# A change to a kernel

A Trainium2 kernel in Tile for eight cores. Each change is traced through the code before it is run; then its result is given, and at the end why.

## The inputs

From the reference program:

~~~python
kernel_name = 'mk_adj_resnorm_d2_adj_r2_7188f0'
_drawn_inputs = setup_float32
def setup_float32(seed: int=0):
    np.random.seed(seed)
    _w = jnp.asarray
    def _rec_inputs():
        import jax
        import jax.numpy as jnp
        _gk = jax.random.key(0)
        x = -0.0002037 + 1 * jax.random.normal(jax.random.fold_in(_gk, 1), (5000, 128), jnp.float32)
        _a = jax.random.bernoulli(jax.random.fold_in(_gk, 2), 0.0032, (5000, 5000))
        _a = jnp.logical_or(_a, jnp.swapaxes(_a, -1, -2))
        _a = jnp.logical_or(_a, jnp.eye(5000, dtype=bool))
        _af = _a.astype(jnp.float32)
        adj = _af
        return (x, adj)
    x, adj = _rec_inputs()
    def _L0_gnn_setup():
        import jax, jax.numpy as jnp
        import numpy as np
        N = 5000
        F = 128
        C = 16
        AL = 0.1
        EPS = 1e-12
        key = jax.random.key(0)
        k1, k2, k3, k4 = jax.random.split(key, 4)
        A = (jax.random.uniform(k1, (N, N)) > 0.99).astype(jnp.float32)
        x = jax.random.normal(k2, (N, F), dtype=jnp.float32)
        h0 = jax.random.normal(k3, (N, F), dtype=jnp.float32)
        labels = jax.random.randint(k4, (N,), 0, C)
        y = jax.nn.one_hot(labels, C, dtype=jnp.float32)
        return {'input': x, 'A': A, 'h0': h0, 'y': y}
    _L0_gnn_all = _L0_gnn_setup()
    _L0_gnn_in = {k: v for k, v in _L0_gnn_all.items() if k in ('h0', 'y')}
    del _L0_gnn_all
    def _L1_gnn_setup():
        import jax, jax.numpy as jnp
        import numpy as np
        N = 3072
        HID = 128
        T = 350
        DENSITY = 0.05
        key = jax.random.key(0)
        k1, k2, k3, k4, k5, k6 = jax.random.split(key, 6)
        h = jax.random.normal(k1, (N, HID), dtype=jnp.float32)
        a = jax.random.uniform(k2, (N, N), dtype=jnp.float32)
        mask = jax.random.uniform(k3, (N, N)) < DENSITY
        adj = jnp.where(mask, a, 0.0)
        simlar = jax.random.normal(k4, (N, N), dtype=jnp.float32)
        s = 1.0 / np.sqrt(HID)
        W_proj = jax.random.uniform(k5, (HID, HID), minval=-s, maxval=s, dtype=jnp.float32)
        b_proj = jnp.zeros((HID,), dtype=jnp.float32)
        W_gcn = jax.random.uniform(k6, (HID, HID), minval=-s, maxval=s, dtype=jnp.float32)
        b_gcn = jnp.zeros((HID,), dtype=jnp.float32)
        return {'h': h, 'adj': adj, 'simlar': simlar, 'W_proj': W_proj, 'b_proj': b_proj, 'W_gcn': W_gcn, 'b_gcn': b_gcn}
    _L1_gnn_all = _L1_gnn_setup()
    _L1_gnn_in = {k: v for k, v in _L1_gnn_all.items() if k in ('W_proj', 'b_proj', 'W_gcn', 'b_gcn')}
    del _L1_gnn_all
    return {'x': x, 'adj': adj, 'L0_gnn_h0': _L0_gnn_in['h0'], 'L0_gnn_y': _L0_gnn_in['y'], 'L1_gnn_W_proj': _L1_gnn_in['W_proj'], 'L1_gnn_b_proj': _L1_gnn_in['b_proj'], 'L1_gnn_W_gcn': _L1_gnn_in['W_gcn'], 'L1_gnn_b_gcn': _L1_gnn_in['b_gcn']}
def setup_float32(seed=0):
    import zlib
    import numpy as np
    out = dict(_drawn_inputs(seed))
    spreads = {'L1_gnn_b_proj': (0.0, 0.1), 'L1_gnn_b_gcn': (0.0, 0.1)}
    factors = {}
    for name, (base, spread) in spreads.items():
        noise = np.random.default_rng([zlib.crc32(name.encode()), seed]).standard_normal(out[name].shape)
        drawn = base * np.exp(spread * noise) if base else spread * noise
        out[name] = jnp.asarray(drawn.astype(out[name].dtype))
    for name, factor in factors.items():
        out[name] = (out[name] * factor).astype(out[name].dtype)
    return out
def setup_inputs():
    return {k: jnp.asarray(v).astype(jnp.bfloat16) for k, v in setup_float32(0).items()}
~~~

## The kernel

This version passes the check below.

~~~python
from contextlib import ExitStack
import numpy as np
from concourse import bass, mybir, tile
from concourse.kernels.custom_comms.mesh import tile_mesh_allgather_device
BF = mybir.dt.bfloat16
F16 = mybir.dt.float16
F32 = mybir.dt.float32
I32 = mybir.dt.int32
U16 = mybir.dt.uint16
Alu = mybir.AluOpType
Act = mybir.ActivationFunctionType
ET = mybir.EngineType
N = 5000
F = 128
C = 16
R = 8
S = 640
LAST = N - S
DUP = 7 * S - LAST
JB = 40
TOPK = 350.0
SCALE = 256.0
DIRECT = ()
GI = (256, 256, 128)
GS = ((0, 1), (2, 3), (4,))
CHUNKS = ((0, 0, 8), (0, 8, 8), (0, 16, 8), (0, 24, 16), (1, 0, 8), (1, 8, 8), (1, 16, 8), (1, 24, 16), (2, 0, 16), (2, 16, 24))
SP_LOADS = (
    (0, 0, 8), ("x", 0, 4), (0, 8, 8), ("x", 4, 4), (0, 16, 8), ("x", 8, 4), (0, 24, 11), ("x", 12, 4), (0, 35, 5), ("x", 16, 4),
    (1, 0, 8), ("x", 20, 4), (1, 8, 8), ("x", 24, 4), (1, 16, 8), ("x", 28, 4), (1, 24, 11), ("x", 32, 3), (1, 35, 5), ("x", 35, 5),
    (2, 0, 16), (2, 16, 19), (2, 35, 5))
UNITS = tuple((g, j, n) for g in range(2) for (j, n) in ((0, 8), (8, 8), (16, 8), (24, 8), (32, 8))) + (
    (2, 0, 16), (2, 16, 16), (2, 32, 8))
def input_shard_spec():
    return {}
ORDER = (
    -8, 0, 2, -2, 4, 6, 24, 8, -2, 10, 22, 12, 20, 18, 28, 16, -1, 14, 148, 32, 248, 152, 150, 272, 154, 252, 257, 156, 36, 251, -1, 158, 160, 262,
    40, 254, -1, 162, 164, 264, -1, 166, 168, 274, 44, 270, 288, 170, 48, 172, 298, 174, 176, 280, 283, 290, 266, 178, 180, 314, 278, 296, 52, 286,
    184, 300, 268, 276, 56, 182, 316, 324, 302, 305, 60, 284, 188, 340, 322, 64, 186, 292, 352, 116, 354, -1, 306, 190, 192, 368, 378, 68, 310, 196,
    370, 72, 294, 194, 124, 318, 363, 342, 308, 376, 198, 200, 326, 76, 348, 358, 312, 204, 394, 80, 320, 202, 356, 350, 396, 398, 206, 208, 420, 360,
    84, 402, 364, 212, 88, 406, 136, 400, 210, 330, 344, 592, 430, 422, 216, 132, 415, 424, 218, 413, 92, 140, 335, 426, 96, 380, 408, 214, 428, 432,
    346, 366, 100, 220, 410, 446, 224, 222, 104, 404, 328, 485, 448, 456, 226, 228, 389, 332, 372, 437, 418, 439, 374, 458, 108, 120, 450, 230, 384,
    454, 596, 472, 232, 452, 234, 598, 128, 476, 600, 112, 474, 336, 382, 482, 602, 480, 478, 338, 604, 236, 500, 682, 238, 240, 606, 502, 504, 564,
    242, 144, 608, 506, 526, 610, 390, 508, 386, 244, 612, 530, 246, 626, 614, 594, 440, 532, 628, 616, 528, 618, -1, 620, 434, 630, 416, 622, 534,
    624, -3, 632, 686, 258, 464, 552, 260, 698, 466, 634, 556, 580, 444, 636, 558, 554, 638, 584, 582, 442, 560, 460, 640, 588, 586, 566, 470, 642,
    736, 654, 644, 590, 656, 646, 658, 572, 724, 648, 660, 392, 570, 650, 662, 700, 664, 652, 666, 718, 575, 463, 712, 578, 690, 568, 668, 706, 538,
    670, 576, 742, 672, 512, 674, 772, 676, 562, 486, 468, 678, 730, 680, 536, 545, 694, 542, 510, 541, 517, 726, 515, 708, 491, 520, 548, 720, 495,
    738, 778, 519, 714, 522, 780, 492, 702, 728, 722, 716, 488, 704, 498, 710, 740, 786, 776, 774, 746, 546, 788, 496, 744, 734, 790, 732, 792, 794,
    782, 550, 752, 784, 748, 750, 796, 524, 758, 756, 798, 754, 770, 808, 768, 766, 810, 764, 812, 762, 814, 760, 816, 830, 832, 834, 802, 804, 836,
    818, 838, 820, 840, 842, 846, 848, 824, 826)
class Plan:
    def __init__(self):
        self.tasks = []
    def add(self, name, engines, fn, *rest, **kw):
        self.tasks.append((list(engines), fn))
    def run(self, idle):
        for o in ORDER:
            if o < 0:
                for _ in range(-o):
                    idle("PE")
            else:
                engines, fn = self.tasks[o // 2]
                fn(engines[o % 2])
def col0(jb):
    return 128 * jb if jb < 35 else LAST + 128 * (jb - 35)
def kernel(tc, ins, outs):
    nc = tc.nc
    out = outs[0]
    x, adj, h0, y = ins["x"], ins["adj"], ins["L0_gnn_h0"], ins["L0_gnn_y"]
    wp, bp, wg, bg = (ins["L1_gnn_W_proj"], ins["L1_gnn_b_proj"], ins["L1_gnn_W_gcn"], ins["L1_gnn_b_gcn"])
    groups = [list(range(8))]
    mask_np = np.zeros((128, 4), dtype=np.float32)
    for q in range(4):
        mask_np[32 * q:32 * q + 32, q] = 1.0
    cst = nc.inline_tensor(np.concatenate([np.eye(128, dtype=np.float32), mask_np], axis=1), name="cst")
    def start_of(eng):
        pid = eng.partition_id()
        return (pid * S - (pid // 7) * DUP).with_bounds(min_val=0, max_val=LAST)
    sb_cm = tc.sbuf_pool(name="sb", bufs=1)
    wk_cm = tc.sbuf_pool(name="wk", bufs=2)
    acc_cm = tc.psum_pool(name="pacc", bufs=1)
    h_cm = tc.psum_pool(name="ph", bufs=1)
    with sb_cm as sb, wk_cm as wk, acc_cm as pa, h_cm as ph, ExitStack() as stack:
        stack.enter_context(tc.manual_schedule())
        A, AC, Fm = {}, {}, {}
        for (g, j0, n) in CHUNKS:
            t = sb.tile([128, n, GI[g]], BF, name=f"a{g}_{j0}")
            for (gg, j, m) in UNITS:
                if gg == g and j0 <= j < j0 + n:
                    A[g, j] = t[:, j - j0:j - j0 + m, :]
            AC[g, j0] = t
        for (g, j0, n) in UNITS:
            Fm[g, j0] = sb.tile([128, n, GI[g]], BF, name=f"f{g}_{j0}")
        xl = sb.tile([128, 5, F], BF, name="xl")
        h0l = sb.tile([128, 5, F], BF, name="h0l")
        xh = sb.tile([128, 5, F], F32, name="xh")
        x1 = sb.tile([128, 5, F], BF, name="x1")
        wpt = sb.tile([128, F], BF, name="wpt")
        wgt = sb.tile([128, F], BF, name="wgt")
        bpt = sb.tile([128, 1], BF, name="bpt")
        bgt = sb.tile([1, F], BF, name="bgt")
        every = [sb.tile([128, R, n, F], BF, name=f"every{g}") for g, n in enumerate((2, 2, 1))]
        mine = [sb.tile([128, n, F], BF, name=f"mine{g}") for g, n in enumerate((2, 2, 1))]
        o_my = [sb.tile([128, n, F], BF, name=f"o_my{g}") for g, n in enumerate((2, 2, 1))]
        fall = sb.tile([128, R, 5], BF, name="fall")
        flag = sb.tile([1, 1], I32, name="flag")
        o_all = [sb.tile([128, R, n, F], BF, name=f"o_all{g}") for g, n in enumerate((2, 2, 1))]
        cstt = sb.tile([128, 132], F32, name="cstt")
        ident = sb.tile([128, 128], BF, name="ident")
        zer = sb.tile([128, 512], BF, name="zer")
        onec = sb.tile([128, 1], BF, name="onec")
        one16 = sb.tile([128, 1], F16, name="one16")
        oner = sb.tile([1, 128], BF, name="oner")
        mhalf = sb.tile([128, 2], F32, name="mhalf")
        bpf = sb.tile([128, 1], F32, name="bpf")
        accA = pa.tile([128, 4, F], F32, name="accA")
        accB = pa.tile([128, 512], F32, name="accB")
        zA = pa.tile([128, 4, F], F32, name="zA")
        hp = ph.tile([128, 2, 256], F32, name="hp")
        def acc(s):
            return accA[:, s, :] if s < 4 else accB[:, 0:128]
        pm = stack.enter_context(tc.psum_pool(name="pm", bufs=2))
        st = start_of(nc.sync)
        stp = start_of(nc.gpsimd)
        with tc.sbuf_pool(name="s0", bufs=1) as s0:
            ypad = s0.tile([128, JB, 32], BF, name="ypad")
            yloc = s0.tile([128, 5, C], BF, name="yloc")
            yrep = s0.tile([128, 5, 4, 32], BF, name="yrep")
            xs = s0.tile([128, JB, F], BF, name="xs")
            mv = s0.tile([128, 4, S], BF, name="mv")
            YT = [s0.tile([128, n, 128], BF, name=f"YT{n}") for n in (2, 8)]
            nc.scalar.dma_start(out=ypad[:, 0:8, 0:C], in_=y[0:1024, :].rearrange("(k p) c -> p k c", p=128))
            nc.scalar.dma_start(out=cstt[:], in_=cst[:, :])
            nc.scalar.dma_start(out=ypad[:, 35:40, 0:C], in_=y[LAST:N, :].rearrange("(k p) c -> p k c", p=128))
            nc.sync.dma_start(out=yloc[:], in_=y[bass.ds(st, S), :].rearrange("(k p) c -> p k c", p=128))
            nc.sync.dma_start(out=ypad[:, 8:35, 0:C], in_=y[1024:4480, :].rearrange("(k p) c -> p k c", p=128))
            def load_small(i, _):
                if i < 4:
                    dst, src = ((xl, x), (h0l, h0))[i // 2]
                    if i % 2:
                        nc.gpsimd.dma_start(out=dst[:, 4, :], in_=src[bass.ds(stp + 512, 128), :])
                    else:
                        nc.gpsimd.dma_start(out=dst[:, 0:4, :].rearrange("p (g e) f -> p g e f", e=2),
                                          in_=src[bass.ds(stp, 512), :].rearrange("(g p e) f -> p g e f", g=2, e=2))
                else:
                    dst, src = ((wpt, wp[:, :]), (wgt, wg[:, :]), (bpt, bp[:, None]), (bgt, bg[None, :]))[i - 4]
                    nc.gpsimd.dma_start(out=dst[:], in_=src)
            def load_a(g, a, n):
                j0 = max(j for (gg, j, m) in CHUNKS if gg == g and j <= a)
                nc.sync.dma_start_transpose(out=AC[g, j0][:, a - j0:a - j0 + n, :],
                                            in_=adj[bass.ds(st + 256 * g, GI[g]), col0(a):col0(a) + 128 * n])
            def load_x(a, n):
                nc.sync.dma_start(out=xs[:, a:a + n, :], in_=x[col0(a):col0(a) + 128 * n, :].rearrange("(k p) f -> p k f", p=128))
            nc.vector.memset(yrep[:, :, :, C:32], 0.0)
            nc.gpsimd.memset(ypad[:, :, C:32], 0.0)
            nc.vector.memset(zer[:], 0.0)
            nc.vector.memset(onec[:], 1.0)
            nc.vector.memset(oner[:], 1.0)
            nc.gpsimd.memset(one16[:], 1.0)
            nc.vector.memset(mhalf[:], -0.5)
            nc.tensor.matmul(accA[:], lhsT=zer[:, 0:128], rhs=zer[:], start=True, stop=True, skip_group_check=True)
            nc.tensor.matmul(accB[:], lhsT=zer[:, 0:128], rhs=zer[:], start=True, stop=True, skip_group_check=True)
            bt = {}
            pl = Plan()
            add = pl.add
            yT = s0.tile([128, S], BF, name="yT")
            def idle(e):
                nc.tensor.matmul(accB[:, 140:384], lhsT=zer[:, 0:128], rhs=zer[:, 0:244], start=False, stop=True, skip_group_check=True)
            def y_reps(e):
                for k in range(5):
                    nc.tensor.transpose(bt["mp"][:, 128 * k:128 * k + 128], yrep[:, k, :, :], ident[:])
            def y_blocks(e, h):
                if h == 0:
                    mp = pm.tile([128, 1024], F32, name="mt")[:].bitcast(BF)
                    bt["mp"], ytp = mp[:, 0:S], mp[:, 1024:1280]
                else:
                    ytp = hp[:].rearrange("p a b -> p (a b)").bitcast(BF)
                n = (2, 8)[h]
                bt["ytp", h] = ytp = ytp.rearrange("p (n c) -> p n c", n=n)
                for t in range(n):
                    nc.tensor.transpose(ytp[:, t, :], ypad[:, 4 * t + 8 * h:4 * t + 8 * h + 4, :], ident[:])
            def make_mv(q, eng):
                if eng == "DVE":
                    nc.vector.tensor_scalar(mv[:, q, :], yT[:], cstt[:, 128 + q:129 + q], None, Alu.mult)
                else:
                    nc.scalar.activation(mv[:, q, :], yT[:], Act.Copy, scale=cstt[:, 128 + q:129 + q])
            add("ident", {"DVE": .14}, lambda e: nc.vector.tensor_copy(ident[:], cstt[:, 0:128]), at=3.1, prio=-9)
            add("ytp0", {"PE": .1}, lambda e: y_blocks(e, 0), ["ident"], -9)
            add("YT0", {"ACT": .2}, lambda e: nc.scalar.copy(YT[0][:], bt["ytp", 0]), ["ytp0"], -9)
            add("yrep", {"DVE": .35}, lambda e: nc.vector.tensor_copy(yrep[:, :, :, 0:C], yloc[:].unsqueeze(2).to_broadcast([128, 5, 4, C])), at=3.8, prio=-9)
            add("mp", {"PE": .5}, y_reps, ["ytp0", "yrep"], -9)
            add("yT", {"DVE": .4}, lambda e: nc.vector.tensor_copy(yT[:], bt["mp"]), ["mp"], -9)
            add("ytp", {"PE": .8}, lambda e: y_blocks(e, 1), ["ident", "YT0"], -9, at=5.6)
            add("YT", {"ACT": .95}, lambda e: nc.scalar.copy(YT[1][:], bt["ytp", 1]), ["ytp"], -9)
            for q in range(4):
                add(("mv", q), {"DVE": .3, "ACT": .65}, lambda e, q=q: make_mv(q, e), ["yT"], -9)
            prev = None
            for li, (what, a, n) in enumerate(SP_LOADS):
                nxt = SP_LOADS[min(li + 1, len(SP_LOADS) - 1)][0]
                if what == "x":
                    c, fn, key = .182 * n, load_x, ("x", a)
                else:
                    c, fn, key = (.112 if what == 2 else .224) * n + (.105 if nxt == "x" else .36), (lambda j, m, g=what: load_a(g, j, m)), ("A", what, a)
                add(key, {"SP": c}, lambda e, fn=fn, a=a, n=n: fn(a, n), ([prev] if prev else []), lat=0.0, at=4.25)
                add(("got", key), {("dma", key): .95}, lambda e: None, [key], lat=0.0)
                prev = key
            for k in range(8):
                add(("s", k), {"Pool": .53}, lambda e, k=k: load_small(k, 1), ["ident"], -9, at=(18, 33, 20.5, 35, 23, 25.5, 28, 30.5)[k])
                add(("got", ("s", k)), {("dma", k): 5}, lambda e: None, [("s", k)], lat=0.0)
            def got_a(g, j0, n):
                return [("got", ("A", w, a)) for w, a, m in SP_LOADS if w == g and a < j0 + n and a + m > j0]
            def got_x(j0, n):
                return [("got", ("x", a)) for w, a, m in SP_LOADS if w == "x" and a < j0 + n and a + m > j0]
            def mm_m(i, o):
                g, j0, n = UNITS[i]
                gi = GI[g]
                mt = pm.tile([128, 1024], F32, name="mt")
                k = 512 // gi
                for c in range(0, 1024, 512):
                    jb = j0 + (1024 * o + c) // gi
                    if jb >= j0 + n:
                        break
                    u = jb // 4
                    nc.tensor.matmul(mt[:, c:c + 512], lhsT=YT[0][:, u, :] if u < 2 else YT[1][:, u - 2, :],
                                     rhs=mv[:, jb % 4:jb % 4 + k, 256 * g:256 * g + gi], start=True, stop=True)
                bt["m", i, o] = mt
            def evac(i, o, eng):
                if (i, "s") not in bt:
                    bt[i, "s"] = s0.tile([128, 2048], BF, name="ms", bufs=3)
                (nc.scalar.copy if eng == "ACT" else nc.gpsimd.tensor_copy)(bt[i, "s"][:, 1024 * o:1024 * o + 1024], bt["m", i, o][:])
            def zero_dup(i, eng):
                g, j0, n = UNITS[i]
                if j0 + n == JB:
                    (nc.gpsimd if eng == "Pool" else nc.vector).memset(A[g, j0][0:DUP, 35 - j0, :], 0.0)
            def mul(i):
                g, j0, n = UNITS[i]
                w = n * GI[g]
                b = s0.tile([128, 2048], BF, name="b", bufs=4)
                ab = s0.tile([128, 2048], BF, name="ab", bufs=2)
                nc.vector.tensor_tensor(b[:, 0:w], bt[i, "s"][:, 0:w], A[g, j0].rearrange("p j i -> p (j i)"), Alu.mult)
                bt[i, "b"] = (b, ab)
            def absb(i):
                w = UNITS[i][2] * GI[UNITS[i][0]]
                b, ab = bt[i, "b"]
                nc.vector.tensor_scalar(ab[:, 0:w].bitcast(U16), b[:, 0:w].bitcast(U16), 0x7FFF, None, Alu.bitwise_and)
            def bx(i, o):
                g, j0, n = UNITS[i]
                gi = GI[g]
                b = bt[i, "b"][0]
                for jj in range(n // 2 * o, n // 2 * o + n // 2):
                    jb = j0 + jj
                    for e, s in enumerate(GS[g]):
                        sl = slice(jj * gi + e, (jj + 1) * gi, len(GS[g]))
                        nc.tensor.matmul(acc(s), lhsT=b[:, sl], rhs=xs[:, jb, :], start=False, stop=(jb == JB - 1), skip_group_check=True)
            def rsum(i):
                g, j0, n = UNITS[i]
                gi = GI[g]
                ab = bt[i, "b"][1]
                for jj in range(n):
                    jb = j0 + jj
                    for e, s in enumerate(GS[g]):
                        sl = slice(jj * gi + e, (jj + 1) * gi, len(GS[g]))
                        nc.tensor.matmul(accB[:, 128 + s:129 + s], lhsT=ab[:, sl], rhs=onec[:], start=False, stop=(jb == JB - 1), skip_group_check=True)
            def relu(i):
                u = UNITS[i]
                nc.vector.tensor_scalar(Fm[u[0], u[1]][:], A[u[0], u[1]], 0.0, SCALE, Alu.max, Alu.mult)
            def quarter(i, h):
                u = UNITS[i]
                o = slice(u[2] // 4 * h, u[2] // 4 * h + u[2] // 4)
                return A[u[0], u[1]][:, o, :], Fm[u[0], u[1]][:, o, :]
            def sq(i, h, e):
                a, f = quarter(i, h)
                (nc.gpsimd if e == "Pool" else nc.vector).tensor_tensor(f, f, a, Alu.mult)
            def tanh(i, h):
                u = UNITS[i]
                f = Fm[u[0], u[1]]
                o = slice(u[2] // 2 * h, u[2] // 2 * h + u[2] // 2)
                nc.scalar.activation(f[:, o, :], f[:, o, :], Act.Tanh, scale=1.0 / SCALE)
            def count_mm(i):
                g, j0, n = UNITS[i]
                hv = Fm[g, j0].bitcast(F16)
                for jj in range(n):
                    for e, s in enumerate(GS[g]):
                        nc.tensor.matmul(accB[:, 133 + s:134 + s], lhsT=hv[:, jj, e::len(GS[g])], rhs=one16[:], start=False, stop=(j0 + jj == JB - 1), skip_group_check=True)
            def ln_bufs(n):
                return (wk.tile([128, n, 6], F32, name=f"bs{n}"), wk.tile([128, n, 2], F32, name=f"mv{n}"),
                        wk.tile([128, n], F32, name=f"ve{n}"), wk.tile([128, n], F32, name=f"rs{n}"))
            def ln_step(k, t, st_, n):
                bs, mv, ve, rs = st_
                if k == 0:
                    for e in range(n):
                        nc.vector.bn_stats(bs[:, e, :], t[:, e, :])
                elif k == 1:
                    for e in range(n):
                        nc.vector.bn_aggr(mv[:, e, :], bs[:, e, :])
                else:
                    nc.vector.tensor_scalar(ve[:], mv[:, :, 1], 1e-5, None, Alu.add)
            def add_ln(key, g, deps, prio):
                n = len(GS[g])
                prev = deps
                for k in range(3):
                    add((key, k), {"DVE": (.2 * n, .075 * n, .07)[k]}, lambda e, k=k: ln_step(k, bt[key][0], bt[key][1], n), prev, prio)
                    prev = [(key, k)]
                add((key, "pow"), {"Pool": .5 + .08 * n}, lambda e: ln_pow(bt[key][1], n), prev, prio)
            def ln_pow(st_, n):
                nc.gpsimd.tensor_tensor(st_[3][:], st_[2][:], mhalf[:, 0:n], Alu.pow)
            def ln_norm(t, n, dst, st, eng=None):
                _, mv, _, rs = st
                for e in range(n):
                    (nc.gpsimd if eng == "Pool" else nc.vector).tensor_scalar(dst(e), t[:, e, :], mv[:, e, 0:1], rs[:, e:e + 1], Alu.subtract, Alu.mult)
            def ln_pre(k, eng=None):
                if k == 2:
                    nc.vector.tensor_copy(bpf[:], bpt[:])
                else:
                    sl = (slice(0, 4), slice(4, 5))[k]
                    if eng == "Pool":
                        nc.gpsimd.tensor_scalar(xh[:, sl, :], h0l[:, sl, :], 0.1, None, Alu.mult)
                        nc.gpsimd.tensor_tensor(xh[:, sl, :], xh[:, sl, :], xl[:, sl, :], Alu.add)
                    else:
                        nc.vector.scalar_tensor_tensor(xh[:, sl, :], h0l[:, sl, :], 0.1, xl[:, sl, :], Alu.mult, Alu.add)
            def ln_a(g, k):
                n = len(GS[g])
                s_ = GS[g][0]
                if k == 0:
                    bt[g, "rr"] = wk.tile([128, n], F32, name=f"rr{n}")
                    nc.vector.tensor_scalar(bt[g, "rr"][:], accB[:, 128 + s_:128 + s_ + n], 1e-12, 1.0 / 0.9, Alu.max, Alu.mult)
                elif k == 1:
                    nc.vector.reciprocal(bt[g, "rr"][:], bt[g, "rr"][:])
                else:
                    t = wk.tile([128, n, F], F32, name=f"t{n}")
                    bt["ln", g] = (t, ln_bufs(n))
                    for e in range(n):
                        nc.vector.scalar_tensor_tensor(t[:, e, :], acc(s_ + e), bt[g, "rr"][:, e:e + 1], xh[:, s_ + e, :], Alu.mult, Alu.add)
            def ln_b(g):
                t, st_ = bt["ln", g]
                ln_norm(t, len(GS[g]), lambda e: x1[:, GS[g][e], :], st_)
            def h_t(g):
                tp = hp[:, 1, :].bitcast(BF)[:, 0:256].rearrange("p (n c) -> p n c", n=2)
                for e in range(len(GS[g])):
                    nc.tensor.transpose(tp[:, e, :], x1[:, GS[g][e], :], ident[:])
                bt[g, "tp"] = tp
            def h_c(g, eng):
                n, gi = len(GS[g]), GI[g]
                bt[g, "x1T"] = wk.tile([128, 256], BF, name="x1T")
                (nc.scalar.copy if eng == "ACT" else nc.vector.tensor_copy)(bt[g, "x1T"][:, 0:gi].rearrange("f (p e) -> f e p", e=n), bt[g, "tp"][:, 0:n, :])
            def h_p(g):
                bt[g, "hg"] = hp[:, 0, :]
                nc.tensor.matmul(bt[g, "hg"][:, 0:GI[g]], lhsT=wpt[:], rhs=bt[g, "x1T"][:, 0:GI[g]], start=True, stop=True)
            def h_n(g):
                bt[g, "h"] = wk.tile([128, 256], BF, name="h1T")
                nc.scalar.activation(bt[g, "h"][:, 0:GI[g]], bt[g, "hg"][:, 0:GI[g]], Act.Tanh, bias=bpf[:])
            def h_g(g):
                bt[g, "gp"] = gp = hp[:, 1, :].rearrange("p (n f) -> p n f", n=2)
                for e in range(len(GS[g])):
                    nc.tensor.matmul(gp[:, e, :], lhsT=bt[g, "h"][:, 128 * e:128 * e + 128], rhs=wgt[:], start=True, stop=True)
            def h_m(g, eng):
                n = len(GS[g])
                (nc.scalar.copy if eng == "ACT" else nc.vector.tensor_copy)(mine[g][:], bt[g, "gp"][:, 0:n, :])
            nu = len(UNITS)
            half = {i: (0, 1) if UNITS[i][2] * GI[UNITS[i][0]] == 2048 else (0,) for i in range(nu)}
            tiles = [(i, o) for i in range(nu) for o in half[i]]
            for n_, (i, o) in enumerate(tiles):
                g = UNITS[i][0]
                add(("m", i, o), {"PE": .45}, lambda e, i=i, o=o: mm_m(i, o),
                    ["YT0" if i == 0 else "YT"] + [("mv", q) for q in range(4)] + ([("ev", *tiles[n_ - 2])] if n_ > 1 else []) + ([("m", *tiles[n_ - 1])] if n_ else []), i - .5)
                if i not in DIRECT:
                    before = [k for k in range(i) if k not in DIRECT]
                    add(("ev", i, o), {"ACT": .91}, lambda e, i=i, o=o: evac(i, o, e),
                        [("m", i, o)] + ([("mul", before[-3])] if len(before) > 2 else []), i)
            for i in range(nu):
                g, j0, n = UNITS[i]
                w = n * GI[g] / 2048
                rd = got_a(g, j0, n)
                if j0 + n == JB:
                    add(("z", i), {"Pool": .2, "DVE": .14}, lambda e, i=i: zero_dup(i, e), got_a(g, j0, n), i - 2)
                    rd = [("z", i)]
                add(("relu", i), {"DVE": .07 + .53 * w}, lambda e, i=i: relu(i), rd, i - .7)
                for h in range(4):
                    add(("sq", i, h), {"Pool": .05 + 1.06 * w, "DVE": .07 + .27 * w}, lambda e, i=i, h=h: sq(i, h, e), [("cm", i)], i)
                for h in range(2):
                    add(("th", i, h), {"ACT": .1 + .85 * w}, lambda e, i=i, h=h: tanh(i, h), [("sq", i, 2 * h), ("sq", i, 2 * h + 1)], 20 + i)
                room = rd + ([("mul", i - 1)] if i else []) + ([("bx", i - 4, 1)] if i > 3 else []) + ([("rs", i - 2)] if i > 1 else [])
                if i in DIRECT:
                    for o in half[i]:
                        add(("ev", i, o), {"DVE": 1.14}, lambda e, i=i, o=o: mul_direct(i, o), [("m", i, o)] + room, i)
                    add(("mul", i), {"nil": 0.0}, lambda e: None, [("ev", i, half[i][-1])], lat=0.0)
                else:
                    add(("mul", i), {"DVE": .07 + 1.07 * w}, lambda e, i=i: mul(i), [("ev", i, half[i][-1])] + room, i)
                add(("abs", i), {"DVE": .07 + .53 * w}, lambda e, i=i: absb(i), [("mul", i)], i)
                for h in range(2):
                    add(("bx", i, h), {"PE": .5 * w}, lambda e, i=i, h=h: bx(i, h), [("mul", i)] + ([("bx", i, 0)] if h else []) + got_x(j0 + n // 2 * h, n // 2), i)
                add(("rs", i), {"PE": .4 * w}, lambda e, i=i: rsum(i), [("abs", i)], i + .1)
                add(("cm", i), {"PE": .4 * w}, lambda e, i=i: count_mm(i), [("relu", i)], i - .6)
            add(("lnp", 0), {"DVE": .6, "Pool": 2.66}, lambda e: ln_pre(0, e), [("got", ("s", 0)), ("got", ("s", 2))], 4.9)
            add(("lnp", 1), {"DVE": .2, "Pool": .98}, lambda e: ln_pre(1, e), [("got", ("s", 1)), ("got", ("s", 3))], 10)
            add(("lnp", 2), {"DVE": .07}, lambda e: ln_pre(2), [("got", ("s", 6))], 5)
            for g in range(3):
                n = len(GS[g])
                last = max(i for i in range(nu) if UNITS[i][0] == g)
                prev = [(k, i) + ((1,) if k == "bx" else ()) for i in range(nu) if UNITS[i][0] == g for k in ("bx", "rs")] + [("lnp", g // 2), ("lnp", 2)]
                pr = (8.4, -10, -10)[g]
                for k in range(3):
                    add(("lna", g, k), {"DVE": (.07, .08, .265 * n)[k]}, lambda e, g=g, k=k: ln_a(g, k), prev, pr)
                    prev = [("lna", g, k)]
                add_ln(("ln", g), g, prev, pr)
                add(("lnb", g), {"DVE": .26 * n}, lambda e, g=g: ln_b(g), [(("ln", g), "pow")], pr)
                chain = ("lnb", g)
                hold = [("hm", g - 1)] if g else [("got", ("s", 5))]
                for nm, eng, c, fn in (("ht", "PE", .15, h_t), ("hc", "DVE", .33, h_c), ("hp", "PE", .15, h_p), ("hn", "ACT", .36, h_n),
                                       ("hg", "PE", .15, h_g), ("hm", "DVE", .33, h_m)):
                    add((nm, g), {eng: c}, lambda e, fn=fn, g=g: fn(g, e) if fn in (h_c, h_m) else fn(g), [chain] + hold, pr)
                    chain, hold = (nm, g), []
            cc_box = []
            cc_stack = ExitStack()
            def open_cc(e):
                cc_box.append(cc_stack.enter_context(tc.collective(replica_groups=groups, sems=7, shared_outs=[t[:] for t in (*every, *o_all, fall)])))
            def gather(i, dst, src, pat="R p k f -> S p R k f"):
                cc = cc_box[0]
                inc = cc.remote_dma_broadcast_einops(dst, src, remote_sem=cc.sems[i], repeat=pat)
                cc.wait_inc(cc.sems[i], inc, acquire=[dst])
            def zs(s):
                return zA[:, s, :] if s < 4 else accB[:, 384:512]
            def z_init(again=False):
                for s in range(5):
                    nc.tensor.matmul(zs(s), lhsT=oner[:], rhs=bgt[:], start=(s == 0 or (again and s == 4)), stop=False, skip_group_check=True)
            def z_mm(i, piece):
                g, j0, n = UNITS[i]
                for jj in range(n):
                    r, l = (j0 + jj) // 5, (j0 + jj) % 5
                    if l // 2 == piece:
                        for e, s in enumerate(GS[g]):
                            nc.tensor.matmul(zs(s), lhsT=Fm[g, j0][:, jj, e::len(GS[g])], rhs=every[piece][:, r, l % 2, :],
                                             start=False, stop=False, skip_group_check=True)
            add("cc", {"Pool": 1.2}, open_cc, [("got", (("A",) + SP_LOADS[-1][:2]))], -5)
            add("Rdy", {"net": 3.0}, lambda e: None, ["cc"])
            for g in range(3):
                add(f"g{g}", {"Pool": .1}, lambda e, g=g: gather(g, every[g][:], mine[g][:]), ["cc", ("hm", g)], -5)
                add(f"G{g}", {"net": 2.6 if g == 2 else 3.3}, lambda e: None, [f"g{g}", "Rdy"])
            add("zi", {"PE": .3}, lambda e: z_init(), [("got", ("s", 7))], 0)
            for i in range(nu):
                w = UNITS[i][2] * len(GS[UNITS[i][0]]) * .067
                for p in range(3):
                    add(("z", i, p), {"PE": (.4, .4, .2)[p] * w}, lambda e, i=i, p=p: z_mm(i, p), ["zi", f"G{p}", ("th", i, 0), ("th", i, 1)], 200 + 20 * UNITS[i][0] + i)
            fgt = sb.tile([128, 5], BF, name="fgt")
            fs = sb.tile([1, 1], F32, name="fs")
            def flag_all(e):
                gather(6, fall[:], fgt[:], "R p k -> S p R k")
            def flag_mm(e):
                bt["fp"] = hp[0:1, 0, 0:5 * R]
                nc.tensor.matmul(bt["fp"], lhsT=onec[:], rhs=fall[:].rearrange("p r k -> p (r k)"), start=True, stop=True)
            def flag_sum(e):
                nc.vector.tensor_reduce(out=fs[:], in_=bt["fp"], op=Alu.add, axis=mybir.AxisListType.X)
                nc.vector.tensor_copy(flag[:], fs[:])
            def flag_my(e):
                nc.vector.tensor_scalar(fgt[:], accB[:, 133:138], TOPK, 0.5, Alu.is_le, Alu.is_lt)
            add("fgt", {"DVE": .1}, flag_my, [("cm", i) for i in range(nu)], -1)
            add("fall", {"Pool": .1}, flag_all, ["fgt"], -1, lat=3.0)
            add("fmm", {"PE": .1}, flag_mm, ["fall"] + [("hm", g) for g in range(3)], 350)
            add("fsum", {"DVE": .3}, flag_sum, ["fmm"], 400)
            o4 = out[0:7 * S, :].rearrange("(r i) f -> r i f", i=S)
            def fin_a(g):
                n, b = len(GS[g]), GS[g][0]
                t2 = wk.tile([128, n, F], F32, name=f"t{n}")
                zz = zA[:, b:b + n, :] if g < 2 else accB[:, 384:512].rearrange("p (e f) -> p e f", e=1)
                nc.vector.scalar_tensor_tensor(t2[:], zz, 0.0, x1[:, b:b + n, :], Alu.max, Alu.add)
                bt["fin", g] = (t2, ln_bufs(n))
            def fin_b(g):
                n, b = len(GS[g]), GS[g][0]
                t2, st_ = bt["fin", g]
                ln_norm(t2, n, lambda e: o_my[g][:, e, :], st_)
            def store(g, q, eng=None):
                n = len(GS[g])
                lo = DUP // 2 if g == 0 else 0
                if q == 0:
                    (eng or nc.sync).dma_start(out=o4[:, 256 * g:256 * g + GI[g], :].rearrange("r (p e) f -> p r e f", e=n), in_=o_all[g][:, 0:7, :, :])
                else:
                    (eng or nc.scalar).dma_start(out=out[LAST + 256 * g + lo * n:LAST + 256 * g + GI[g], :].rearrange("(p e) f -> p e f", e=n), in_=o_all[g][lo:, 7, :, :])
            for g in range(3):
                n = len(GS[g])
                us = [i for i in range(nu) if UNITS[i][0] == g]
                add(("fa", g), {"DVE": .07 + .14 * n}, lambda e, g=g: fin_a(g), [("lnb", g)] + ([("fa", g - 1)] if g else []) + [("z", i, p) for i in us for p in range(3)], -5)
                add_ln(("fin", g), g, [("fa", g)], -5)
                add(("fb", g), {"DVE": .26 * n}, lambda e, g=g: fin_b(g), [(("fin", g), "pow")], -5)
                add(("og", g), {"Pool": .1}, lambda e, g=g: gather(3 + g, o_all[g][:], o_my[g][:]), [("fb", g)], -5, lat=.4)
                add(("ogd", g), {"DMAT": .73 * n}, lambda e: None, [("og", g)], -5, lat=1.8)
                add(("st", g, 0), {"SP": .4}, lambda e, g=g: store(g, 0), [("ogd", g)], -5, lat=0.0)
                add(("st", g, 1), {"ACT": .4}, lambda e, g=g: store(g, 1), [("ogd", g)], -5, lat=0.0)
                add(("std", g), {"DMAT": 1.5}, lambda e: None, [("st", g, 0), ("st", g, 1)], -5, lat=0.0)
            pl.run(idle)
            cc_stack.close()
        with tc.sbuf_pool(name="tl", bufs=1) as tl:
            fb = nc.values_load(flag[0:1, 0:1], min_val=0, max_val=S * R)
            with tc.If(fb > 0, preferred_fallthrough_block=False):
                filt = tl.tile([128, JB * 128], F32, name="filt")
                work = tl.tile([128, JB * 128], F32, name="work")
                raw = tl.tile([128, JB * 128], BF, name="raw")
                fT = tl.tile([128, 128], BF, name="fT")
                mx = tl.tile([128, 8], F32, name="mx")
                z_init(True)
                for s in range(5):
                    g = min(s // 2, 2)
                    e, n = s - GS[g][0], len(GS[g])
                    src = adj[bass.ds(stp + 256 * g, GI[g]), :].rearrange("(p e) j -> p e j", e=n)
                    nc.gpsimd.dma_start(out=raw[:, 0:4480], in_=src[:, e, 0:4480])
                    nc.gpsimd.dma_start(out=raw[:, 4480:5120], in_=src[:, e, LAST:N])
                    nc.vector.memset(raw[:, 4480:4480 + DUP], 0.0)
                    nc.vector.tensor_scalar(work[:], raw[:], 0.0, None, Alu.max)
                    nc.vector.tensor_tensor(work[:], work[:], raw[:], Alu.mult)
                    nc.scalar.activation(filt[:], work[:], Act.Tanh)
                    nc.vector.tensor_copy(work[:], filt[:])
                    left = int(abs(TOPK)) if TOPK > 0 else 350
                    while left > 0:
                        nc.vector.max(out=mx[:], in_=work[:])
                        if left < 8:
                            nc.vector.memset(mx[:, left:8], -2.0)
                        nc.vector.match_replace(out=work[:], in_to_replace=mx[:], in_values=work[:], imm_value=-1.0)
                        left -= 8
                    nc.vector.tensor_scalar(work[:], work[:], 0.0, None, Alu.is_lt)
                    nc.vector.tensor_tensor(raw[:], work[:], filt[:], Alu.mult)
                    for jb in range(JB):
                        tp = hp[:, 1, :].bitcast(BF)[:, 0:128]
                        nc.tensor.transpose(tp, raw[:, 128 * jb:128 * jb + 128], ident[:])
                        nc.vector.tensor_copy(fT[:], tp)
                        r, l = jb // 5, jb % 5
                        nc.tensor.matmul(zs(s), lhsT=fT[:], rhs=every[l // 2][:, r, l % 2, :], start=False, stop=(jb == JB - 1), skip_group_check=True)
                for g in range(3):
                    fin_a(g)
                    for k in range(3):
                        ln_step(k, *bt["fin", g], len(GS[g]))
                    ln_pow(bt["fin", g][1], len(GS[g]))
                    fin_b(g)
                for g in range(3):
                    tile_mesh_allgather_device(tc, o_all[g][:], o_my[g][:], "R p k f -> S p R k f", replica_groups=groups)
                    for q in range(2):
                        store(g, q, nc.gpsimd)
~~~

## The check

Each version is built for the chip and then run in the instruction-level simulator with its race detector on. The run must end, and the outputs must be finite and agree with the reference within bounds. A version can fail by a data race, a semaphore race, a deadlock, NaN or inf, wrong values, a read of memory that it has not written, or a refusal by the build. The simulator fills memory that was never written with NaN and refuses most reads of bytes that still belong to an earlier tile. Tile gives a tile its slot at its first write; tiles of one tag take their slots in the order in which the code first writes them, while other ready work may be reordered; a deadlock over slots is found when the kernel is built. The race detector takes semaphore waits and drains, with what follows from them, as order. Queue order serves between TensorE's matmuls and transposes, except in the row-tile case below; on another engine it does not order a compute instruction's write after an earlier compute instruction's read, whatever the distance. It also counts as data races, when nothing orders them, two engines on one PSUM bank and 32-partition quadrant, reads included; two matmuls from different row tiles of one tiling mode into one bank and quadrant; and two Pool instructions in which different Q7 cores both read or both write the same 16 partitions, the cores being counted from each operand's start partition. A wait on an engine's compute instruction covers its earlier compute instructions. Most reads of SBUF or PSUM bytes last written under another tensor's name are refused, padding included.

## Change 1, to the kernel above

~~~diff
--- before.py
+++ after.py
@@ -33,20 +33,20 @@
 def input_shard_spec():
     return {}
 ORDER = (
-    -8, 0, 2, -2, 4, 6, 24, 8, -2, 10, 22, 12, 20, 18, 28, 16, -1, 14, 148, 32, 248, 152, 150, 272, 154, 252, 257, 156, 36, 251, -1, 158, 160, 262,
-    40, 254, -1, 162, 164, 264, -1, 166, 168, 274, 44, 270, 288, 170, 48, 172, 298, 174, 176, 280, 283, 290, 266, 178, 180, 314, 278, 296, 52, 286,
-    184, 300, 268, 276, 56, 182, 316, 324, 302, 305, 60, 284, 188, 340, 322, 64, 186, 292, 352, 116, 354, -1, 306, 190, 192, 368, 378, 68, 310, 196,
-    370, 72, 294, 194, 124, 318, 363, 342, 308, 376, 198, 200, 326, 76, 348, 358, 312, 204, 394, 80, 320, 202, 356, 350, 396, 398, 206, 208, 420, 360,
-    84, 402, 364, 212, 88, 406, 136, 400, 210, 330, 344, 592, 430, 422, 216, 132, 415, 424, 218, 413, 92, 140, 335, 426, 96, 380, 408, 214, 428, 432,
-    346, 366, 100, 220, 410, 446, 224, 222, 104, 404, 328, 485, 448, 456, 226, 228, 389, 332, 372, 437, 418, 439, 374, 458, 108, 120, 450, 230, 384,
-    454, 596, 472, 232, 452, 234, 598, 128, 476, 600, 112, 474, 336, 382, 482, 602, 480, 478, 338, 604, 236, 500, 682, 238, 240, 606, 502, 504, 564,
-    242, 144, 608, 506, 526, 610, 390, 508, 386, 244, 612, 530, 246, 626, 614, 594, 440, 532, 628, 616, 528, 618, -1, 620, 434, 630, 416, 622, 534,
-    624, -3, 632, 686, 258, 464, 552, 260, 698, 466, 634, 556, 580, 444, 636, 558, 554, 638, 584, 582, 442, 560, 460, 640, 588, 586, 566, 470, 642,
-    736, 654, 644, 590, 656, 646, 658, 572, 724, 648, 660, 392, 570, 650, 662, 700, 664, 652, 666, 718, 575, 463, 712, 578, 690, 568, 668, 706, 538,
-    670, 576, 742, 672, 512, 674, 772, 676, 562, 486, 468, 678, 730, 680, 536, 545, 694, 542, 510, 541, 517, 726, 515, 708, 491, 520, 548, 720, 495,
-    738, 778, 519, 714, 522, 780, 492, 702, 728, 722, 716, 488, 704, 498, 710, 740, 786, 776, 774, 746, 546, 788, 496, 744, 734, 790, 732, 792, 794,
-    782, 550, 752, 784, 748, 750, 796, 524, 758, 756, 798, 754, 770, 808, 768, 766, 810, 764, 812, 762, 814, 760, 816, 830, 832, 834, 802, 804, 836,
-    818, 838, 820, 840, 842, 846, 848, 824, 826)
+    -8, 24, 0, 2, -2, 4, 6, 8, 28, -5, 10, 18, 23, 20, 16, 32, 252, 152, 36, 154, 276, 12, 254, 257, 261, 156, 14, -2, 258, 40, 158, 160, 44, 278, -1,
+    162, 164, 266, 302, 166, 168, 286, 48, 268, 270, 170, 52, 292, 274, 280, 172, 283, 174, 176, 284, 294, 272, 178, 304, 180, 56, 300, 318, 182, 184,
+    60, 328, 262, 320, 188, 308, 64, 330, 326, 264, 296, 68, 344, 356, 120, 298, 190, 310, 322, 313, 307, 186, 354, 346, 72, -1, 358, 288, 76, 192,
+    128, 372, 196, 290, 338, 352, 382, 384, 194, 324, 80, 362, 374, 408, 84, 198, 335, 200, 364, 410, 380, 202, 204, 398, 434, 366, 206, 88, 208, 400,
+    -1, 92, 140, 316, 212, 436, 360, 402, 424, 314, 348, 136, 404, 210, 419, 460, 415, 96, 144, 406, 443, 214, 216, 100, 439, 597, 445, 350, 462, 370,
+    220, 104, 426, 428, 368, 450, 432, 108, 430, 218, 148, 376, 452, 440, 222, 224, 417, 389, 458, 112, 391, 446, 124, 228, 387, 488, 378, 600, 336,
+    516, 226, 454, 602, 476, 456, 230, 132, 232, 116, 332, 604, 478, 480, 234, 606, 484, 342, 702, 608, 568, 482, 686, 570, 236, 610, 612, 504, 238,
+    240, 614, 594, 486, 242, 572, 616, 508, 578, 506, 340, 510, 530, 512, 599, 244, 618, 630, 246, 248, 576, 620, 632, 532, 574, 622, 534, 624, 634,
+    250, 626, 536, 628, 556, 538, 582, 690, 470, 540, 580, -1, 636, 422, 560, 466, 584, 562, 394, 638, 588, 640, 558, 642, 590, 448, 586, 564, 412,
+    644, 592, 776, 658, 646, 660, 710, 392, 648, 662, 650, 716, 664, 652, 666, 420, 654, 668, 704, 670, 656, 722, 469, 694, 524, 672, 728, 474, 465,
+    674, 740, 676, 522, 542, 678, 746, 680, 490, 472, 682, 566, 684, 514, 545, 698, 396, 546, 752, 551, 499, 778, 706, 497, 494, 493, 552, 718, 521,
+    712, 519, 730, 782, 502, 548, 724, 780, 720, 500, 714, 784, 726, 732, 708, 554, 756, 790, 754, 744, 792, 742, 528, 794, 738, 734, 796, 798, 526,
+    736, 762, 800, 760, 758, 802, 750, 748, 774, 812, 772, 770, 814, 768, 816, 766, 818, 764, 820, 786, 834, 836, 806, 808, 838, 840, 788, 842, 822,
+    844, 824, 846, 850, 852, 828, 830)
 class Plan:
     def __init__(self):
         self.tasks = []
@@ -132,7 +132,6 @@
             nc.scalar.dma_start(out=cstt[:], in_=cst[:, :])
             nc.scalar.dma_start(out=ypad[:, 35:40, 0:C], in_=y[LAST:N, :].rearrange("(k p) c -> p k c", p=128))
             nc.sync.dma_start(out=yloc[:], in_=y[bass.ds(st, S), :].rearrange("(k p) c -> p k c", p=128))
-            nc.sync.dma_start(out=ypad[:, 8:35, 0:C], in_=y[1024:4480, :].rearrange("(k p) c -> p k c", p=128))
             def load_small(i, _):
                 if i < 4:
                     dst, src = ((xl, x), (h0l, h0))[i // 2]
@@ -148,6 +147,8 @@
                 j0 = max(j for (gg, j, m) in CHUNKS if gg == g and j <= a)
                 nc.sync.dma_start_transpose(out=AC[g, j0][:, a - j0:a - j0 + n, :],
                                             in_=adj[bass.ds(st + 256 * g, GI[g]), col0(a):col0(a) + 128 * n])
+            def load_y(e):
+                nc.sync.dma_start(out=ypad[:, 8:35, 0:C], in_=y[1024:4480, :].rearrange("(k p) c -> p k c", p=128))
             def load_x(a, n):
                 nc.sync.dma_start(out=xs[:, a:a + n, :], in_=x[col0(a):col0(a) + 128 * n, :].rearrange("(k p) f -> p k f", p=128))
             nc.vector.memset(yrep[:, :, :, C:32], 0.0)
@@ -189,7 +190,7 @@
             add("yrep", {"DVE": .35}, lambda e: nc.vector.tensor_copy(yrep[:, :, :, 0:C], yloc[:].unsqueeze(2).to_broadcast([128, 5, 4, C])), at=3.8, prio=-9)
             add("mp", {"PE": .5}, y_reps, ["ytp0", "yrep"], -9)
             add("yT", {"DVE": .4}, lambda e: nc.vector.tensor_copy(yT[:], bt["mp"]), ["mp"], -9)
-            add("ytp", {"PE": .8}, lambda e: y_blocks(e, 1), ["ident", "YT0"], -9, at=5.6)
+            add("ytp", {"PE": .8}, lambda e: y_blocks(e, 1), ["ident", "YT0", ("got", "yr")], -9)
             add("YT", {"ACT": .95}, lambda e: nc.scalar.copy(YT[1][:], bt["ytp", 1]), ["ytp"], -9)
             for q in range(4):
                 add(("mv", q), {"DVE": .3, "ACT": .65}, lambda e, q=q: make_mv(q, e), ["yT"], -9)
@@ -200,9 +201,13 @@
                     c, fn, key = .182 * n, load_x, ("x", a)
                 else:
                     c, fn, key = (.112 if what == 2 else .224) * n + (.105 if nxt == "x" else .36), (lambda j, m, g=what: load_a(g, j, m)), ("A", what, a)
-                add(key, {"SP": c}, lambda e, fn=fn, a=a, n=n: fn(a, n), ([prev] if prev else []), lat=0.0, at=4.25)
+                add(key, {"SP": c}, lambda e, fn=fn, a=a, n=n: fn(a, n), ([prev] if prev else []), lat=0.0, at=2.85)
                 add(("got", key), {("dma", key): .95}, lambda e: None, [key], lat=0.0)
                 prev = key
+                if li == 0:
+                    add("yr", {"SP": 1.55}, load_y, [key], lat=0.0)
+                    add(("got", "yr"), {("dma", "yr"): .95}, lambda e: None, ["yr"], lat=0.0)
+                    prev = "yr"
             for k in range(8):
                 add(("s", k), {"Pool": .53}, lambda e, k=k: load_small(k, 1), ["ident"], -9, at=(18, 33, 20.5, 35, 23, 25.5, 28, 30.5)[k])
                 add(("got", ("s", k)), {("dma", k): 5}, lambda e: None, [("s", k)], lat=0.0)
~~~

### Trace

1. The diff, in order.
   - `ORDER` is replaced.
   - The direct load of `ypad[:, 8:35, 0:C]` leaves the prologue.
   - `load_y` holds the same DMA on `nc.sync`.
   - `ytp` gets a dependency on `("got", "yr")` and loses `at`; this is planner metadata.
   - `at=4.25` becomes `2.85`, which `Plan.add` ignores.
   - `"yr"` and its `got` are added after load 0, so later task numbers move by 2.
   - No tile, tag, shape or semaphore is new.

2. Numbering. `run` calls `self.tasks[o // 2]` with engine `o % 2`.
   - Tasks 0-11 run from ident to mv. Load 0 is 12, yr is 14, and load li≥1 is 14+2·li, the last being 58.
   - Small loads are 60..74 (even), m/ev are 76..125, and units start at 126.
   - The z, relu and cm of unit 12 are 284, 285 and 297. lnp is 298-300, and the LN chains are 301-342.
   - cc is 343, g0/g1/g2 are 345/347/349, and zi is 351. z(i,p) is 352+3i+p, fgt is 391, and fa is 395/406/417.
   - The last store is 426, and the largest entry, 852, is 426. The table matches the list length.

3. Is ypad written before it is read? `ytp0` (entry 2) reads `ypad` blocks 0..7, loaded on the scalar queue in the prologue. `ytp` (entry 12) reads blocks 8..39: 35..39 come from the prologue, and 8..34 from `load_y`. Entry 28 (yr) stands in the first row well before 12, so the write is traced first and Tile places the DMA wait. The padding columns C:32 are memset in the prologue under the same tile. Closed.

4. Which YT do the early mask matmuls use? m(0,0) (152) stands before ytp. It covers jb 0 and 2, so u=0 and `YT[0]`. m(0,1) (156) has jb 4 and 6, so u=1, still `YT[0]`, which entry 4 wrote. m(1,0) (160) has u=2 and reads `YT[1]`, written by entry 14 earlier in that row. The four mv entries 18, 23, 20, 16 all precede 152.

5. PSUM slots of `mt`, bufs=2. The first tile is mp with its half `ytp0`; its readers YT0 and yT (entries 4 and 10) precede m(0,1), which needs that slot. Later:
   - m(1,0) follows ev(0,0), entry 154; m(2,0) (168) follows ev(1,0) (162).
   - Unit 4 is odd: ev(4,1), entry 190, comes before ev(4,0), entry 186. `evac` creates `ms` at whichever is first. m(5,0), entry 192, follows both.
   - At the end, m(12,0) (248) follows ev(11,0) (242).

   `ytp` goes into `hp`, whose next user ht0 (618) is far after YT. No slot cycle here.

6. SBUF tags.
   - `ms`, bufs=3, needs mul(i-3) before ev(i): ev(3,0) 178 after mul0 266; ev(4,1) 190 after mul1 292; ev(8,0) 218 after mul5 398; ev(12,0) 250 after mul9 504.
   - `b`, bufs=4, needs bx(i-4,1) and abs(i-4) before mul(i): mul4 372 after bx(0,1) 272; mul7 450 after bx(3,1) 350; mul8 476 after bx(4,1) 378; mul12 584 after bx(8,1) 482.
   - `ab`, bufs=2, needs rs(i-2) before abs(i): abs2 320 after rs0 274; abs7 452 after rs5 406; abs12 586 after rs10 538.

   Each earlier tile's last reader is traced before the slot's new writer.

7. Inputs before reads.
   - relu0 252 follows load 24; relu2 304 follows load 44; relu7 436 follows load 84; relu10 516 follows load 108; relu12 570 follows z12 568 and load 116.
   - relu4 358 and relu9 490 follow z4 356 and z9 488.
   - x blocks: bx(0,1) follows 40; bx(1,1) 298 follows 56; bx(2,1) 324 follows 72; bx(4,0) 376 follows 96 and 104.

8. Does `sq` overwrite Fm before it is counted? cm0 276 precedes 254/257/258/261. cm5 408 precedes 387..392. cm9 514 precedes 493..499. cm11 566 precedes 545..551. Tanh follows its two quarters: th(6,0) 420 after 412 and 415; th(9,1) 502 after 497 and 499; th(11,1) 554 after 548 and 551. Every sq of units 0..12 appears once.

9. LN and the collective.
   - lna(0,2) 606 follows all bx of units 0..4 and lnp0 597. lna(2,2) 662 follows lnp1 599 and bx(12,1) 590. hn0 624 follows lnp2 600; hp0 622 follows wpt 136; zi 702 follows bgt 148.
   - cc 686 follows the last load 116; g0 690, g1 694 and g2 698 follow cc and their hm (628, 656, 684).
   - z(i,1) begins with 778 after 694; z(i,2) begins with 780 after 698.
   - fa0 790 follows 704..732; fa1 812 follows 734..762; fa2 834 follows 764..768, 770..774 and 776..780. fgt 782 follows all thirteen cm; fmm 786 follows fall 784 and hm2. Stores 806/808, 828/830, 850/852 follow og 802, 824, 846.

10. Engine parities. Odd entries may name only tasks with two engines. Most are `sq`. Three take branches the old order did not: 23 is mv3 on ACT, 597 and 599 are lnp0 and lnp1 on Pool.
    - mv3 is `activation(..., Act.Copy, scale=cstt[:, 131:132])`, a [128,1] fp32 scale from SBUF; the Trainium skill's ScalarE page allows a per-partition pointer for scale. Values times 0 or 1 are exact.
    - lnp on Pool writes `xh` by `tensor_scalar`, then `tensor_tensor` adds bf16 `xl`. All operands are SBUF, which the GPSIMD page permits. Both use partitions 0..127 from start 0, so each core reads its own writes. The result is the same fp32 sum up to rounding. Loads 120/128 and 124/132 precede them.

11. Does the earlier transpose collide with anything? Transposes are all on `nc.sync`, one stream, with y as a plain DMA between them; the DMA page says a transpose beside ordinary DMAs needs nothing. `idle` writes accB columns 140:384, used by no one, and TensorE queue order covers it against the other accB matmuls.

12. Weighing. No read precedes its writer, no slot waits on a later reader, and no parity names a missing engine. The riskiest new access is ytp's read of ypad 8..34, closed by entry 28 preceding entry 12. What remains is builder acceptance of the three newly taken engine branches. The forecast is a pass.

Verdict before the run: it passes the check (chance of passing: 88 in 100).

### Result

The version passed the check.

## Why change 1 passed

A near version read memory that it had not written, or went out of bounds:

~~~text
concourse.bass_interp.WorkerFailure: Worker process crashed during simulation: 1 (exit code 1), 2 (exit code 1), 3 (exit code 1), 4 (exit code 1), 5 (exit code 1), 6 (exit code 1), 7 (exit code 1), 8 (exit code 1)
Worker 1 raised RuntimeError: Attempt to read data for sbuf tensor ms_815 (id: 96) accessed memory that's potentially conflicting with
- ms_551 (line 233, id: 85)
(The other workers' errors are in this exception's `raised`, and on stderr.)
~~~

From that version to this one:

~~~diff
--- before.py
+++ after.py
@@ -34,18 +34,18 @@
     return {}
 ORDER = (
-    -8, 24, 0, 2, -2, 4, 6, 8, 28, -5, 10, 17, 20, 18, 22, 32, 252, 152, 36, 154, 156, 276, 12, 158, 256, 259, 261, -3, 40, 14, 266, 254, 44, 160,
-    278, 162, 164, 268, 302, 48, 166, 281, 282, 168, 270, 52, 170, 292, 172, 284, 274, 174, 176, 286, 294, -1, 178, 180, 304, 56, 300, 318, 182, 184,
-    60, 328, 186, 188, 307, 312, 320, 272, 64, 190, 192, 330, 68, 326, 356, 344, 290, 120, 196, 308, 296, 288, 354, 346, 72, 322, 332, 372, 262, 352,
-    76, 298, 334, 194, 374, 324, 358, 198, 200, 336, 80, 384, 380, 202, 204, 84, 410, 136, 382, 206, 208, 361, 362, 398, 408, 314, 212, 88, 128, 348,
-    365, 210, 92, 140, 402, 436, 310, 434, 424, 214, 216, 460, 338, 368, 220, 400, 428, 426, 96, 340, 144, 406, 100, 393, 432, 390, 419, 316, 404,
-    413, 462, 350, 104, 386, 218, 430, 450, 486, 108, 222, 388, 224, 452, 376, 342, 488, 596, 378, 148, 228, 112, 476, 124, 454, 230, 366, 456, 600,
-    478, 396, 458, 480, 602, 504, 132, 370, 484, 116, 416, 482, 604, 226, 506, 508, 606, 510, 264, 568, 512, 686, 608, 232, 630, 610, 632, 612, 234,
-    236, 634, 614, 702, 570, 414, 238, 616, 240, 636, 618, 242, 244, 620, 530, 599, 622, 594, 246, 248, 578, 638, 532, 534, 250, 466, 556, 536, 624,
-    394, 626, 538, 628, 560, 640, 584, 690, 422, 642, 562, 558, 464, 588, 420, 644, 564, 586, 590, 470, 646, 577, 592, 648, 582, 658, 650, 660, -1,
-    440, 652, 662, 472, 664, 654, 728, 666, 668, 656, 722, 670, 573, 716, 575, 694, 442, 672, 580, 710, 469, 674, 704, 676, 444, 490, 678, 776, 680,
-    734, 542, 474, 682, 514, 684, 566, 493, 698, 448, 740, 499, 546, 495, 724, 545, 500, 718, 549, 438, 730, 516, 712, 552, 706, 496, 446, 720, 726,
-    732, 714, 550, 708, 502, 780, 738, 790, 540, 792, 742, 554, 782, 744, 794, 784, 756, 796, 521, 754, 798, 523, 748, 750, 800, 746, 519, 736, 802,
-    525, 752, 526, 758, 786, 528, 762, 788, 760, 774, 812, 778, 768, 814, 766, 764, 816, 818, 770, 820, 806, 808, 772, 822, 834, 824, 836, 838, 840,
-    842, 844, 846, 828, 830, 850, 852)
+    -8, 24, 0, 2, -2, 4, 6, 8, 28, -5, 10, 18, 23, 20, 16, 32, 252, 152, 36, 154, 276, 12, 254, 257, 261, 156, 14, -2, 258, 40, 158, 160, 44, 278, -1,
+    162, 164, 266, 302, 166, 168, 286, 48, 268, 270, 170, 52, 292, 274, 280, 172, 283, 174, 176, 284, 294, 272, 178, 304, 180, 56, 300, 318, 182, 184,
+    60, 328, 262, 320, 188, 308, 64, 330, 326, 264, 296, 68, 344, 356, 120, 298, 190, 310, 322, 313, 307, 186, 354, 346, 72, -1, 358, 288, 76, 192,
+    128, 372, 196, 290, 338, 352, 382, 384, 194, 324, 80, 362, 374, 408, 84, 198, 335, 200, 364, 410, 380, 202, 204, 398, 434, 366, 206, 88, 208, 400,
+    -1, 92, 140, 316, 212, 436, 360, 402, 424, 314, 348, 136, 404, 210, 419, 460, 415, 96, 144, 406, 443, 214, 216, 100, 439, 597, 445, 350, 462, 370,
+    220, 104, 426, 428, 368, 450, 432, 108, 430, 218, 148, 376, 452, 440, 222, 224, 417, 389, 458, 112, 391, 446, 124, 228, 387, 488, 378, 600, 336,
+    516, 226, 454, 602, 476, 456, 230, 132, 232, 116, 332, 604, 478, 480, 234, 606, 484, 342, 702, 608, 568, 482, 686, 570, 236, 610, 612, 504, 238,
+    240, 614, 594, 486, 242, 572, 616, 508, 578, 506, 340, 510, 530, 512, 599, 244, 618, 630, 246, 248, 576, 620, 632, 532, 574, 622, 534, 624, 634,
+    250, 626, 536, 628, 556, 538, 582, 690, 470, 540, 580, -1, 636, 422, 560, 466, 584, 562, 394, 638, 588, 640, 558, 642, 590, 448, 586, 564, 412,
+    644, 592, 776, 658, 646, 660, 710, 392, 648, 662, 650, 716, 664, 652, 666, 420, 654, 668, 704, 670, 656, 722, 469, 694, 524, 672, 728, 474, 465,
+    674, 740, 676, 522, 542, 678, 746, 680, 490, 472, 682, 566, 684, 514, 545, 698, 396, 546, 752, 551, 499, 778, 706, 497, 494, 493, 552, 718, 521,
+    712, 519, 730, 782, 502, 548, 724, 780, 720, 500, 714, 784, 726, 732, 708, 554, 756, 790, 754, 744, 792, 742, 528, 794, 738, 734, 796, 798, 526,
+    736, 762, 800, 760, 758, 802, 750, 748, 774, 812, 772, 770, 814, 768, 816, 766, 818, 764, 820, 786, 834, 836, 806, 808, 838, 840, 788, 842, 822,
+    844, 824, 846, 850, 852, 828, 830)
 class Plan:
     def __init__(self):
~~~

The riskiest point is the `ms` tile, which for units 0 to 11 two `evac` calls fill and one `mul` reads whole: `bt[i, "s"][:, 0:w]`, w=2048. Unit 12 has a single evacuation and w=1024. `run` simply executes `ORDER`, and `add` discards dependencies. The listed one is weak too: `[("ev", i, half[i][-1])]` names only the last half.

Entries are 154+8i for ev(i,0) and 158+8i for ev(i,1). In the version after change 1, unit 4 runs 190 before 186, yet 372 (mul 4) follows both. Unit 9 runs 226, 230, then 504 (mul 9).

The near version has 230 early but `480, 602, 504, 132, 370, 484, 116, 416, 482, 604, 226`. There mul 9 reads columns 0 to 1023 before ev(9,0) writes them. With `bufs=3` those bytes last belonged to an earlier `ms` tile, by rotation unit 6's. That is the read of `ms_815` against `ms_551`. The message does not name the units, but in the near version's `ORDER` unit 9 is the only one whose `mul` stands before one of its evacuations, so `ms_815` is unit 9's. The ids fit unit 6 for `ms_551`: from 202, where unit 6's `ms` is created, to 230, where unit 9's is, the near order creates eight `b` and `ab` tiles (398, 424, 450, 476) and three `ms` tiles, and 96 - 85 is 11.

The deciding rule is the check's: most reads of bytes last written under another tensor's name are refused, and `mul`'s read was. What prevents it is the place of 226 ahead of 504 in `ORDER`. The original kernel, in its own numbering, also has both unit 9 evacuations, 222 and 226, before mul 9 at 500. Chip behaviour of the near version: not run.

The trace in hindsight. The forecast was right. Step 2's numbering, which recounts correctly, and step 6's slot order decided it. Step 6 tested whether a slot's old reader (mul i-3) precedes the new `ev`, but never whether both halves' `ev` precede the same unit's `mul`; that is exactly what the near version broke. Step 5 noticed that unit 4's halves are swapped and stopped at m(5,0), without placing mul4 372 after 186. Step 12's "No read precedes its writer" therefore rested on an untested pair, though it holds for all thirteen units. The result settles step 12's open doubt: builder acceptance of mv3 on ACT and of lnp0 and lnp1 on Pool.

To carry over. When a hand-kept issue table replaces dependencies, check for each tile filled in pieces that every piece's writer stands before its whole-tile reader, besides checking slot reuse, and do not trust a listed dependency that names only the last piece.
